# A change to a kernel

A Trainium2 kernel in Tile for eight cores. Each change is traced through the code before it is run; then its result is given, and at the end why.

## The inputs

From the reference program:

~~~python
kernel_name = 'mk_conv_preact_d1_conv_nchw384_r2_6287c4'
_drawn_inputs = setup_float32
def setup_float32(seed: int=0):
    np.random.seed(seed)
    _w = jnp.asarray
    def _rec_inputs():
        import jax
        import jax.numpy as jnp
        _gk = jax.random.key(0)
        x = -0.0001538 + 1 * jax.random.normal(jax.random.fold_in(_gk, 1), (16, 192, 32, 32), jnp.float32)
        return x
    x = _rec_inputs()
    def _L0_conv_setup():
        import jax, jax.numpy as jnp
        import numpy as np
        DIM = 192
        DIM_HEAD = 32
        NUM_HEAD = DIM // DIM_HEAD
        SCALE = DIM_HEAD ** (-0.5)
        key = jax.random.key(0)
        k1, k2, k3, k4 = jax.random.split(key, 4)
        x = jax.random.normal(k1, (16, DIM, 32, 32), dtype=jnp.float32)
        qkv_w = jax.random.normal(k2, (3 * DIM, DIM), dtype=jnp.float32) * DIM ** (-0.5)
        proj_w = jax.random.normal(k3, (DIM, DIM), dtype=jnp.float32) * DIM ** (-0.5)
        proj_b = jax.random.normal(k4, (DIM,), dtype=jnp.float32) * 0.01
        return {'x': x, 'qkv_w': qkv_w, 'proj_w': proj_w, 'proj_b': proj_b}
    _L0_conv_all = _L0_conv_setup()
    _L0_conv_in = {k: v for k, v in _L0_conv_all.items() if k in ('qkv_w', 'proj_w', 'proj_b')}
    del _L0_conv_all
    return {'x': x, 'L0_conv_qkv_w': _L0_conv_in['qkv_w'], 'L0_conv_proj_w': _L0_conv_in['proj_w'], 'L0_conv_proj_b': _L0_conv_in['proj_b']}
def setup_float32(seed=0):
    import zlib
    import numpy as np
    out = dict(_drawn_inputs(seed))
    spreads = {}
    factors = {'L0_conv_proj_b': 6.007}
    for name, (base, spread) in spreads.items():
        noise = np.random.default_rng([zlib.crc32(name.encode()), seed]).standard_normal(out[name].shape)
        drawn = base * np.exp(spread * noise) if base else spread * noise
        out[name] = jnp.asarray(drawn.astype(out[name].dtype))
    for name, factor in factors.items():
        out[name] = (out[name] * factor).astype(out[name].dtype)
    return out
def setup_inputs():
    return {k: jnp.asarray(v).astype(jnp.bfloat16) for k, v in setup_float32(0).items()}
~~~

## The kernel

This version passes the check below.

~~~python
import numpy as np
import ml_dtypes
from concourse import mybir
from concourse.libnrt import PhysicalAddress, get_dma_mask_from_physical, logical_to_physical_core_id
BF16 = mybir.dt.bfloat16
F32 = mybir.dt.float32
ACT = mybir.ActivationFunctionType
ALU = mybir.AluOpType
AX = mybir.AxisListType
ENG = mybir.EngineType
NB = 2
H = 96
N = 1024
QC = 256
KB = 8
NG = 8
SINGLE = 43
PAIRED = ((1, 3, 5, 7),) + ((3, 5, 7),) * 4 + ((1, 5, 7),) * 2 + ((3, 5),)
UNPAIRED = tuple(tuple(k for k in range(8) if k not in p and k + 1 not in p) for p in PAIRED)
ND = tuple(3 * (len(p) + len(u)) for p, u in zip(PAIRED, UNPAIRED))
SCALE = 32 ** -0.5
EPS = 1e-5
def input_shard_spec():
    return {"x": (("core_a", "core_b", "hbm"), None, None, None)}
def _constants():
    bf = np.zeros((128, 128 + 96), np.float32)
    bf[:, 0:128] = np.eye(128)
    for j in range(3):
        bf[:, 128 + 42 * j:128 + 42 * j + (10, 10, 12)[j]] = 1.0
    g = np.zeros((128, 2 * 96 + 32), np.float32)
    for p in range(128):
        for c in range(192):
            if c // 6 == p // 4:
                g[p, c] = 1.0 / 6.0
    g[96:128, 192:224] = np.eye(32)
    return np.concatenate([bf.astype(ml_dtypes.bfloat16), g.view(ml_dtypes.bfloat16)], axis=1)
def kernel(tc, ins, outs):
    nc = tc.nc
    x, wqkv, wp, pb = (ins["x"], ins["L0_conv_qkv_w"], ins["L0_conv_proj_w"], ins["L0_conv_proj_b"])
    out = outs[0]
    cst_d = nc.inline_tensor(_constants(), name="cst")
    xv = x.rearrange("b (h p) a w -> b p h (a w)", h=2)
    outv = out.rearrange("(r b) (h p) a w -> b h p r (a w)", b=2, h=2)
    with (
        tc.sbuf_pool(name="const", bufs=1) as cp,
        tc.sbuf_pool(name="big", bufs=1) as bp,
        tc.sbuf_pool(name="work", bufs=2) as wk,
        tc.sbuf_pool(name="ptp", bufs=8) as ptp,
        tc.sbuf_pool(name="psp", bufs=4) as psp,
        tc.psum_pool(name="sps", bufs=2) as sps,
        tc.psum_pool(name="odps", bufs=1) as odps,
        tc.psum_pool(name="otps", bufs=1) as otps,
    ):
        recv = [bp.tile([H, 8, 512], BF16, name=f"recv{g}") for g in range(NG)]
        with tc.collective(
            replica_groups=[list(range(8))], shared_outs=[r[:] for r in recv], sems=NG
        ) as cc:
          with tc.manual_schedule():
            xt = [bp.tile([H, 2, N], BF16, name=f"x{b}") for b in range(NB)]
            wn = cp.tile([H, 6, 192], BF16, name="wn")
            wpn = cp.tile([H, 2, 192], BF16, name="wpn")
            cst = cp.tile([128, 224 + 448], BF16, name="cst_s")
            cbf = cst[:, 0:224]
            cg = cst[:, 224:672].bitcast(F32)
            pbt = cp.tile([H, 2], BF16, name="pbt")
            xs = [bp.tile([128, 1536], BF16, name=f"xs{b}") for b in range(NB)]
            epst = cp.tile([H, 1], F32, name="epst")
            nc.gpsimd.memset(epst[:], EPS)
            zero = cp.tile([128, 512], BF16, name="zero")
            nc.vector.memset(zero[:], 0.0)
            nc.scalar.preload_act_table_set("natural_log_exp_and_others")
            xsv = x.rearrange("b c a w -> b (c a w)").rearrange("b (p f) -> b p f", p=128)
            nc.sync.dma_start(out=xs[0][:], in_=xsv[0])
            nc.scalar.dma_start(out=cst[:], in_=cst_d[:, :])
            nc.sync.dma_start(out=wn[:].rearrange("p k c -> p (k c)"), in_=wqkv.rearrange("(p k) c -> p (k c)", p=H))
            nc.sync.dma_start(out=xt[0][:], in_=xv[0])
            nc.sync.dma_start(out=wpn[:].rearrange("p k c -> p (k c)"), in_=wp.rearrange("(p k) c -> p (k c)", p=H))
            nc.sync.dma_start(out=xs[1][:], in_=xsv[1])
            nc.sync.dma_start(out=xt[1][:], in_=xv[1])
            nc.sync.dma_start(out=pbt[:], in_=pb.rearrange("(k p) -> p k", p=H))
            ident = cbf[:H, 0:96]
            wt = cp.tile([128, 2, 576], BF16, name="wt")
            nc.gpsimd.memset(wt[H:128], 0.0)
            wpt = cp.tile([H, 2, 192], BF16, name="wpt")
            xn = [bp.tile([128, 2, N], BF16, name=f"xn{b}") for b in range(NB)]
            for b in range(NB):
                nc.gpsimd.memset(xn[b][H:128], 0.0)
            gstat = [bp.tile([128, 2, 2], F32, name=f"gs{b}") for b in range(NB)]
            bst = [bp.tile([128, 3, 6], F32, name=f"bst{b}") for b in range(NB)]
            def gn_stats(b, c):
                nc.vector.bn_stats(out=bst[b][:, c, :], in_=xs[b][:, c * 512:(c + 1) * 512])
            def gn_aggr(b, n):
                m = gstat[b][:, 0, :]
                nc.vector.bn_aggr(out=m, in_=bst[b][:, 0:n])
                nc.vector.scalar_tensor_tensor(out=m[:, 1:2], in0=m[:, 0:1], scalar=m[:, 0:1], in1=m[:, 1:2],
                                               op0=ALU.mult, op1=ALU.add)
            def gn_sums_act(b):
                junk = wk.tile([128, 2, 512], BF16, name="gnjunk", bufs=1)
                m = gstat[b][:, 1, :]
                nc.scalar.activation(out=junk[:, 0], in_=xs[b][:, 1024:1536], func=ACT.Copy, scale=1.0 / 1024, accum_out=m[:, 0:1])
                nc.scalar.activation(out=junk[:, 1], in_=xs[b][:, 1024:1536], func=ACT.Square, scale=1.0 / 32, accum_out=m[:, 1:2])
            def gn_coeffs(b):
                ps = otps.tile([H, 2, 2, 2], F32, name="oth")
                n = 2 if b == 0 else 1
                for hh in range(2):
                    nc.tensor.matmul(out=ps[:, hh, 0:n, :].rearrange("p n k -> p (n k)"), lhsT=cg[:, hh * 96:hh * 96 + 96],
                                     rhs=gstat[b][:, 0:n, :].rearrange("p n k -> p (n k)"), start=True, stop=True)
                gm = wk.tile([H, 2, 2], F32, name="gm")
                if n == 2:
                    nc.vector.tensor_reduce(out=gm[:], in_=ps[:].rearrange("p h n k -> p h k n"), axis=AX.X, op=ALU.add)
                else:
                    nc.vector.tensor_scalar(out=gm[:], in0=ps[:, :, 0, :], scalar1=1.5, scalar2=None, op0=ALU.mult)
                var = wk.tile([H, 2], F32, name="gnvar")
                for hh in range(2):
                    nc.vector.scalar_tensor_tensor(out=var[:, hh:hh + 1], in0=gm[:, hh, 0:1], scalar=gm[:, hh, 0:1],
                                                   in1=gm[:, hh, 1:2], op0=ALU.mult, op1=ALU.subtract)
                rs = wk.tile([H, 2], F32, name="gnrs")
                nc.vector.tensor_scalar(out=var[:], in0=var[:], scalar1=-1.0, scalar2=0.0, op0=ALU.mult, op1=ALU.max)
                if b == 0:
                    lg = wk.tile([H, 2], F32, name="gnln")
                    nc.scalar.activation(out=lg[:], in_=var[:], func=ACT.Ln, bias=epst[:, 0:1])
                    nc.scalar.activation(out=rs[:], in_=lg[:], func=ACT.Exp, scale=-0.5)
                else:
                    half = wk.tile([H, 2], F32, name="gnhalf")
                    nc.gpsimd.memset(half[:], -0.5)
                    nc.gpsimd.tensor_scalar(out=var[:], in0=var[:], scalar1=EPS, scalar2=None, op0=ALU.add)
                    nc.gpsimd.tensor_tensor(out=rs[:], in0=var[:], in1=half[:], op=ALU.pow)
                nb = wk.tile([H, 2], F32, name="gnnb")
                if b == 0:
                    nc.vector.scalar_tensor_tensor(out=nb[:], in0=gm[:, :, 0], scalar=-1.0, in1=rs[:], op0=ALU.mult, op1=ALU.mult)
                else:
                    nc.gpsimd.tensor_tensor(out=nb[:], in0=gm[:, :, 0], in1=rs[:], op=ALU.mult)
                    nc.gpsimd.tensor_scalar(out=nb[:], in0=nb[:], scalar1=-1.0, scalar2=None, op0=ALU.mult)
                return rs, nb
            def gn_apply(eng, b, hh, rs, nb, c0, c1):
                eng.tensor_scalar(out=xn[b][0:H, hh, c0:c1], in0=xt[b][:, hh, c0:c1],
                                  scalar1=rs[:, hh:hh + 1], scalar2=nb[:, hh:hh + 1], op0=ALU.mult, op1=ALU.add)
            kt = [[bp.tile([H, 2, QC], BF16, name=f"kt{b}_{c}") for c in range(4)] for b in range(NB)]
            qt = [[bp.tile([H, 2, QC], BF16, name=f"qt{b}_{c}") for c in range(4)] for b in range(NB)]
            vt = [[bp.tile([128, 2, 192], BF16, name=f"vt{b}_{c}") for c in range(4)] for b in range(NB)]
            def qk_mm(ps, b, c, w0):
                for hh in range(2):
                    for ch in range(2):
                        nc.tensor.matmul(out=ps[:, hh * QC:(hh + 1) * QC],
                                         lhsT=wt[:, ch, w0 + hh * 96:w0 + hh * 96 + 96],
                                         rhs=xn[b][:, ch, c * QC:(c + 1) * QC], start=ch == 0, stop=ch == 1)
            def k_item(b, c):
                ps = otps.tile([H, 512], F32, name="oth")
                qk_mm(ps, b, c, 192)
                nc.vector.tensor_copy(out=kt[b][c][:].rearrange("p h q -> p (h q)"), in_=ps[:])
            def q_item(b, c):
                ps = otps.tile([H, 512], F32, name="oth")
                qk_mm(ps, b, c, 0)
                nc.vector.tensor_copy(out=qt[b][c][:].rearrange("p h q -> p (h q)"), in_=ps[:])
            def v_item(b, pr):
                ps = otps.tile([128, 2, 256], F32, name="oth")
                for k in range(2):
                    t0 = (pr * 2 + k) * 128
                    for ch in range(2):
                        nc.tensor.matmul(out=ps[:, k, 0:192], lhsT=xn[b][:, ch, t0:t0 + 128],
                                         rhs=wt[:, ch, 384:576], start=ch == 0, stop=ch == 1)
                nc.vector.tensor_copy(out=vt[b][pr][:], in_=ps[:, :, 0:192])
            def unit(u):
                return u // 32, (u // 8) % 4, u % 8
            s_tiles, p_tiles, ps_tiles, od_tiles, at_tiles = {}, {}, {}, {}, {}
            def qk(u):
                b, c, kb = unit(u)
                st = sps.tile([128, 3, 2, QC], F32, name="sps")
                s_tiles[u] = st
                for hh in range(2):
                    for j in range(3):
                        nc.tensor.matmul(out=st[:, j, hh, :],
                                         lhsT=kt[b][kb // 2][32 * j:32 * j + 32, hh, (kb % 2) * 128:(kb % 2) * 128 + 128],
                                         rhs=qt[b][c][32 * j:32 * j + 32, hh, :], start=True, stop=True)
            def expo(u):
                pt = ptp.tile([128, 3, 2, QC], BF16, name="pt")
                p_tiles[u] = pt
                nc.scalar.activation(out=pt[:].rearrange("p a b c -> p (a b c)"),
                                     in_=s_tiles[u][:].rearrange("p a b c -> p (a b c)"), func=ACT.Exp, scale=SCALE)
            def pair_add(u):
                t = psp.tile([128, 3, 512], BF16, name="psum2")
                ps_tiles[u] = t
                nc.vector.tensor_tensor(out=t[:].rearrange("p a b -> p (a b)"),
                                        in0=p_tiles[u - 1][:].rearrange("p a b c -> p (a b c)"),
                                        in1=p_tiles[u][:].rearrange("p a b c -> p (a b c)"), op=ALU.add)
            dq = []
            dcount = {}
            def av(u):
                b, c, kb = unit(u)
                g = u // 8
                if kb == 0:
                    od_tiles[g] = odps.tile([128, 512], F32, name="od")
                    dcount[g] = 0
                od = od_tiles[g]
                v = vt[b][kb // 2]
                def d_one():
                    if dq:
                        src, j = dq.pop(0)
                        nc.tensor.matmul(out=od[96:128, :], lhsT=cbf[:, 128 + 32 * j:160 + 32 * j], rhs=src(j),
                                         start=dcount[g] == 0, stop=dcount[g] == ND[g] - 1, skip_group_check=True,
                                         tile_position=(0, 96))
                        dcount[g] += 1
                if kb in UNPAIRED[g]:
                    dq.extend((lambda j: p_tiles[u][:, j].rearrange("p a b -> p (a b)"), j) for j in range(3))
                elif kb in PAIRED[g]:
                    dq.extend((lambda j: ps_tiles[u][:, j, :], j) for j in range(3))
                for hh in range(2):
                    d_one()
                    for j in range(3):
                        h = hh * 3 + j
                        nc.tensor.matmul(out=od[32 * j:32 * j + 32, hh * QC:(hh + 1) * QC],
                                         lhsT=v[:, kb % 2, 32 * h:32 * h + 32],
                                         rhs=p_tiles[u][:, j, hh, :], start=(kb == 0 and hh == 0),
                                         stop=(kb == 7), skip_group_check=True, tile_position=(0, 32 * j))
                while kb == 7 and dq:
                    d_one()
            ods_tiles, rt_tiles, rb_tiles = {}, {}, {}
            def od_copy(g):
                t = wk.tile([128, 512], F32, name="ods")
                ods_tiles[g] = t
                nc.vector.tensor_copy(out=t[:], in_=od_tiles[g][:])
            def recip(g):
                tp = otps.tile([128, 4, 32], F32, name="oth")
                for k in range(4):
                    nc.tensor.transpose(out=tp[:, k, :], in_=ods_tiles[g][96:128, k * 128:(k + 1) * 128],
                                        identity=cg[96:128, 192:224])
                rt = wk.tile([128, 4, 3], BF16, name="rt")
                with nc.allow_low_precision(reason="bf16 softmax denominators"):
                    nc.vector.reciprocal(out=rt[:], in_=tp[:, :, 0:30:10])
                re = wk.tile([128, 4, 3, 32], BF16, name="re")
                nc.vector.tensor_copy(out=re[:], in_=rt[:].unsqueeze(3).broadcast_to([128, 4, 3, 32]))
                rt_tiles[g] = re
            def norm(g):
                rb = otps.tile([H, 512], F32, name="oth")
                rt = rt_tiles[g]
                for k in range(4):
                    nc.tensor.matmul(out=rb[:, k * 128:(k + 1) * 128],
                                     lhsT=rt[:, k].rearrange("p a b -> p (a b)"),
                                     rhs=cbf[:, 0:128], start=True, stop=True)
                at = wk.tile([H, 2, QC], BF16, name="at", bufs=3)
                at_tiles[g] = at
                nc.vector.tensor_tensor(out=at[:].rearrange("p h q -> p (h q)"), in0=ods_tiles[g][0:96, :], in1=rb[:], op=ALU.mult)
            def proj(g):
                b, c = g // 4, g % 4
                ps = otps.tile([H, 2, QC], F32, name="oth")
                for oh in range(2):
                    for ih in range(2):
                        nc.tensor.matmul(out=ps[:, oh, :], lhsT=wpt[:, ih, oh * 96:oh * 96 + 96],
                                         rhs=at_tiles[g][:, ih, :], start=ih == 0, stop=ih == 1)
                y = bp.tile([H, 2, QC], BF16, name=f"y{g}")
                for oh in range(2):
                    nc.vector.scalar_tensor_tensor(out=y[:, oh, :], in0=ps[:, oh, :], scalar=pbt[:, oh:oh + 1],
                                                   in1=xt[b][:, oh, c * QC:(c + 1) * QC], op0=ALU.add, op1=ALU.add)
                return y
            def send(g, y):
                b, c = g // 4, g % 4
                yf = y[:].rearrange("p h q -> p (h q)")
                for arm in tc.SwitchCoreId([ENG.Pool, ENG.SP], n=128):
                    base = arm.logical - arm.logical % 8
                    r = arm.logical % 8
                    if r:
                        dst = PhysicalAddress.from_phys(logical_to_physical_core_id(base))
                        cc.remote_dma(recv[g][:, r, :], yf, remote_sem=cc.sems[g], pid=dst.pnc, routing_id=dst.rid,
                                      dma_engine_mask=get_dma_mask_from_physical(arm.pa.phys, dst.phys))
                    else:
                        inc = sum(get_dma_mask_from_physical(logical_to_physical_core_id(base + k), arm.pa.phys).bit_count()
                                  for k in range(1, 8))
                        if g == 0:
                            cc.wait_entry_barrier(synchronizes=[recv[0][:]])
                        for h in range(2):
                            nc.sync.dma_start(out=outv[b, h, :, 0, c * QC:(c + 1) * QC], in_=y[:, h, :])
                        cc.wait_inc(cc.sems[g], inc, acquire=[recv[g][:]])
                        rv = recv[g][:].rearrange("p r (h q) -> p r h q", h=2)
                        for h in range(2):
                            nc.sync.dma_start(out=outv[b, h, :, 1:8, c * QC:(c + 1) * QC], in_=rv[:, 1:8, h, :])
            def copy_w(eng, ch, c0, c1, tp):
                n = (c1 - c0) // 6
                eng(out=wt[0:H, ch, c0:c1].rearrange("c (p k) -> c p k", k=6),
                    in_=tp[:, ch, 0:576].rearrange("c (k p) -> c p k", k=6)[:, c0 // 6:c1 // 6, :])
            def warm(n):
                for _ in range(n):
                    nc.tensor.matmul(out=wps[:], lhsT=zero[:, 0:128], rhs=zero[:], start=True, stop=True)
            wps = odps.tile([128, 512], F32, name="od")
            warm(9)
            tp = sps.tile([H, 3, 1024], BF16, name="sps")
            gn_stats(0, 0)
            gn_sums_act(0)
            gn_stats(0, 1)
            gn_aggr(0, 2)
            for ch in range(2):
                for k in range(6):
                    nc.tensor.transpose(out=tp[:, ch, k * 96:(k + 1) * 96], in_=wn[:, k, ch * 96:(ch + 1) * 96],
                                        identity=ident)
            for ch in range(2):
                copy_w(nc.scalar.copy, ch, 0, 384, tp)
            rs, nb = gn_coeffs(0)
            warm(7)
            gn_apply(nc.vector, 0, 0, rs, nb, 0, 256)
            nc.scalar.activation(out=xn[0][0:H, 1, 0:256], in_=xt[0][:, 1, 0:256], func=ACT.Identity, scale=rs[:, 1:2], bias=nb[:, 1:2])
            for ch in range(2):
                copy_w(nc.scalar.copy, ch, 384, 576, tp)
            pk = [sps.tile([H, 512], F32, name="sps") for _ in range(2)]
            qk_mm(pk[0], 0, 0, 192)
            qk_mm(pk[1], 0, 0, 0)
            warm(3)
            nc.scalar.copy(out=kt[0][0][:].rearrange("p h q -> p (h q)"), in_=pk[0][:])
            gn_apply(nc.vector, 0, 0, rs, nb, 256, 512)
            gn_apply(nc.vector, 0, 1, rs, nb, 256, 512)
            nc.vector.tensor_copy(out=qt[0][0][:, 0, :], in_=pk[1][:, 0:256])
            nc.scalar.copy(out=qt[0][0][:, 1, :], in_=pk[1][:, 256:512])
            for hh in range(2):
                gn_apply(nc.vector, 0, hh, rs, nb, 512, 1024)
            def wp_item():
                tp2 = otps.tile([H, 2, 192], BF16, name="oth")
                for k in range(2):
                    for ch in range(2):
                        nc.tensor.transpose(out=tp2[:, ch, k * 96:(k + 1) * 96], in_=wpn[:, k, ch * 96:(ch + 1) * 96],
                                            identity=ident)
                for ch in range(2):
                    nc.vector.tensor_copy(out=wpt[:, ch, :].rearrange("c (p k) -> c p k", k=2),
                                          in_=tp2[:, ch, :].rearrange("c (k p) -> c p k", k=2))
            items = {}
            def at_period(i, f, *a):
                items.setdefault(i, []).append((f, a))
            for i, it in ((0, (k_item, 0, 1)), (1, (v_item, 0, 0)), (2, (k_item, 0, 2)), (3, (k_item, 0, 3)),
                          (4, (v_item, 0, 1)), (5, (q_item, 0, 1)), (6, (v_item, 0, 2)), (7, (wp_item,)),
                          (8, (v_item, 0, 3)), (10, (q_item, 0, 2)), (15, (q_item, 0, 3))):
                at_period(i, *it)
            for k in range(3):
                at_period(5 + k, gn_stats, 1, k)
            at_period(8, gn_aggr, 1, 3)
            for i in (1, 2):
                at_period(i, warm, 2)
            co = {}
            def coeffs1():
                co[1] = gn_coeffs(1)
            def apply1(hh):
                gn_apply(nc.gpsimd, 1, hh, co[1][0], co[1][1], 0, N)
            at_period(9, coeffs1)
            at_period(9, apply1, 0)
            at_period(9, apply1, 1)
            for i, it in ((16, (k_item, 1, 0)), (17, (q_item, 1, 0)), (18, (k_item, 1, 1)), (23, (k_item, 1, 2)),
                          (24, (k_item, 1, 3)), (25, (v_item, 1, 0)), (26, (v_item, 1, 1)),
                          (31, (v_item, 1, 2)), (32, (q_item, 1, 1)), (33, (v_item, 1, 3)), (41, (q_item, 1, 2)), (47, (q_item, 1, 3))):
                at_period(i, *it)
            NU = NG * 8
            avs = {i: [i - 3] for i in range(3, SINGLE)}
            avs.update({i: [i - 4, i - 3] for i in range(SINGLE + 1, NU - 1, 2)})
            avs.update({NU - 1: [NU - 4], NU: [NU - 3, NU - 2], NU + 1: [NU - 1]})
            qk(0)
            for i in range(NU + 2):
                if i + 1 < NU:
                    qk(i + 1)
                if i < NU:
                    expo(i)
                early = i < SINGLE
                g = i // 8 - 1
                if 8 <= i < NU and i % 8 == 3 + early:
                    recip(g)
                if early and i % 8 == 3:
                    for f, a in items.pop(i, []):
                        f(*a)
                if 8 <= i < NU and not early and i % 8 == 5:
                    send(g, proj(g))
                for u in avs.get(i, []):
                    av(u)
                    if u % 8 == 7:
                        od_copy(u // 8)
                if 8 <= i < NU and i % 8 == 4 + early:
                    norm(g)
                if early and 8 <= i and i % 8 == 6:
                    send(g, proj(g))
                for f, a in items.pop(i, []):
                    f(*a)
                if 0 < i <= NU and (i - 1) % 8 in PAIRED[(i - 1) // 8]:
                    pair_add(i - 1)
            recip(NG - 1)
            norm(NG - 1)
            send(NG - 1, proj(NG - 1))
~~~

## The check

Each version is built for the chip and then run in the instruction-level simulator with its race detector on. The run must end, and the outputs must be finite and agree with the reference within bounds. A version can fail by a data race, a semaphore race, a deadlock, NaN or inf, wrong values, a read of memory that it has not written, or a refusal by the build. The simulator fills memory that was never written with NaN and refuses most reads of bytes that still belong to an earlier tile. Tile gives a tile its slot at its first write; tiles of one tag take their slots in the order in which the code first writes them, while other ready work may be reordered; a deadlock over slots is found when the kernel is built.

## Change 1, to the kernel above

~~~diff
--- before.py
+++ after.py
@@ -1,6 +1,6 @@
 import numpy as np
 import ml_dtypes
-from concourse import mybir
+from concourse import bass, mybir
 from concourse.libnrt import PhysicalAddress, get_dma_mask_from_physical, logical_to_physical_core_id
 BF16 = mybir.dt.bfloat16
 F32 = mybir.dt.float32
@@ -20,6 +20,7 @@
 ND = tuple(3 * (len(p) + len(u)) for p, u in zip(PAIRED, UNPAIRED))
 SCALE = 32 ** -0.5
 EPS = 1e-5
+LIMIT = 78.0
 def input_shard_spec():
     return {"x": (("core_a", "core_b", "hbm"), None, None, None)}
 def _constants():
@@ -65,6 +66,12 @@
             pbt = cp.tile([H, 2], BF16, name="pbt")
             xs = [bp.tile([128, 1536], BF16, name=f"xs{b}") for b in range(NB)]
             epst = cp.tile([H, 1], F32, name="epst")
+            ones = cp.tile([H, 128], F32, name="ones")
+            mask = cp.tile([H, 3], F32, name="mask")
+            nc.gpsimd.memset(ones[:], 1.0)
+            nc.gpsimd.memset(mask[:], 0.0)
+            for j in range(3):
+                nc.gpsimd.memset(mask[32 * j:32 * j + 32, j:j + 1], 1.0)
             nc.gpsimd.memset(epst[:], EPS)
             zero = cp.tile([128, 512], BF16, name="zero")
             nc.vector.memset(zero[:], 0.0)
@@ -135,31 +142,60 @@
             def gn_apply(eng, b, hh, rs, nb, c0, c1):
                 eng.tensor_scalar(out=xn[b][0:H, hh, c0:c1], in0=xt[b][:, hh, c0:c1],
                                   scalar1=rs[:, hh:hh + 1], scalar2=nb[:, hh:hh + 1], op0=ALU.mult, op1=ALU.add)
-            kt = [[bp.tile([H, 2, QC], BF16, name=f"kt{b}_{c}") for c in range(4)] for b in range(NB)]
-            qt = [[bp.tile([H, 2, QC], BF16, name=f"qt{b}_{c}") for c in range(4)] for b in range(NB)]
-            vt = [[bp.tile([128, 2, 192], BF16, name=f"vt{b}_{c}") for c in range(4)] for b in range(NB)]
+            kta = bp.tile([H, NB, 2, N], BF16, name="kta")
+            qta = bp.tile([H, NB, 2, N], BF16, name="qta")
+            vta = bp.tile([128, NB, 2, KB, 96], BF16, name="vta")
+            ata = bp.tile([H, 2, NB, 2, N], BF16, name="ata")
+            kmax = bp.tile([H, NB, 4], F32, name="kmax")
+            qmax = bp.tile([H, NB, 4], F32, name="qmax")
+            scales = bp.tile([128, 10], F32, name="scales")
             def qk_mm(ps, b, c, w0):
                 for hh in range(2):
                     for ch in range(2):
                         nc.tensor.matmul(out=ps[:, hh * QC:(hh + 1) * QC],
                                          lhsT=wt[:, ch, w0 + hh * 96:w0 + hh * 96 + 96],
                                          rhs=xn[b][:, ch, c * QC:(c + 1) * QC], start=ch == 0, stop=ch == 1)
+            def absmax_dve(src, mx, b, c):
+                nc.vector.tensor_reduce(out=mx[:, b, c:c + 1], in_=src, axis=AX.X, op=ALU.max, apply_absolute_value=True)
+            def absmax(dst, mx, b, c):
+                v = dst[:, b, :, c * QC:(c + 1) * QC]
+                nc.vector.tensor_reduce(out=mx[:, b, c:c + 1], in_=v, axis=AX.XY, op=ALU.max, apply_absolute_value=True)
             def k_item(b, c):
                 ps = otps.tile([H, 512], F32, name="oth")
                 qk_mm(ps, b, c, 192)
-                nc.vector.tensor_copy(out=kt[b][c][:].rearrange("p h q -> p (h q)"), in_=ps[:])
+                nc.vector.tensor_copy(out=kta[:, b, :, c * QC:(c + 1) * QC], in_=ps[:].rearrange("p (h q) -> p h q", h=2))
+                absmax(kta, kmax, b, c)
             def q_item(b, c):
                 ps = otps.tile([H, 512], F32, name="oth")
                 qk_mm(ps, b, c, 0)
-                nc.vector.tensor_copy(out=qt[b][c][:].rearrange("p h q -> p (h q)"), in_=ps[:])
-            def v_item(b, pr):
+                nc.vector.tensor_copy(out=qta[:, b, :, c * QC:(c + 1) * QC], in_=ps[:].rearrange("p (h q) -> p h q", h=2))
+                absmax(qta, qmax, b, c)
+            def bound_mm(ps, b, c, k0, k1):
+                n = k1 - k0
+                prod = wk.tile([H, 3, n], F32, name=f"prod{n}")
+                nc.vector.scalar_tensor_tensor(out=prod[:], in0=mask[:].unsqueeze(2).broadcast_to([H, 3, n]),
+                                               scalar=qmax[:, b, c:c + 1],
+                                               in1=kmax[:, b, k0:k1].unsqueeze(1).broadcast_to([H, 3, n]),
+                                               op0=ALU.mult, op1=ALU.mult)
+                nc.tensor.matmul(out=ps, lhsT=ones[:], rhs=prod[:].rearrange("p a b -> p (a b)"), start=True, stop=True)
+            def bound_scale(ps, col):
+                mx = wk.tile([128, 1], F32, name="bmax")
+                nc.vector.tensor_reduce(out=mx[:], in_=ps, axis=AX.X, op=ALU.max)
+                nc.vector.tensor_scalar(out=scales[:, col:col + 1], in0=mx[:], scalar1=LIMIT / SCALE, scalar2=SCALE,
+                                        op0=ALU.is_lt, op1=ALU.mult)
+            def v_item(b, pr, *bounds):
                 ps = otps.tile([128, 2, 256], F32, name="oth")
                 for k in range(2):
                     t0 = (pr * 2 + k) * 128
                     for ch in range(2):
                         nc.tensor.matmul(out=ps[:, k, 0:192], lhsT=xn[b][:, ch, t0:t0 + 128],
                                          rhs=wt[:, ch, 384:576], start=ch == 0, stop=ch == 1)
-                nc.vector.tensor_copy(out=vt[b][pr][:], in_=ps[:, :, 0:192])
+                for col, c, k0, k1 in bounds:
+                    bound_mm(ps[:, 0, 192:192 + 3 * (k1 - k0)], b, c, k0, k1)
+                nc.vector.tensor_copy(out=vta[:, b, :, 2 * pr:2 * pr + 2, :].rearrange("p h k c -> p k h c"),
+                                      in_=ps[:, :, 0:192].rearrange("p k (h c) -> p k h c", h=2))
+                for col, c, k0, k1 in bounds:
+                    bound_scale(ps[:, 0, 192:192 + 3 * (k1 - k0)], col)
             def unit(u):
                 return u // 32, (u // 8) % 4, u % 8
             s_tiles, p_tiles, ps_tiles, od_tiles, at_tiles = {}, {}, {}, {}, {}
@@ -170,13 +206,15 @@
                 for hh in range(2):
                     for j in range(3):
                         nc.tensor.matmul(out=st[:, j, hh, :],
-                                         lhsT=kt[b][kb // 2][32 * j:32 * j + 32, hh, (kb % 2) * 128:(kb % 2) * 128 + 128],
-                                         rhs=qt[b][c][32 * j:32 * j + 32, hh, :], start=True, stop=True)
+                                         lhsT=kta[32 * j:32 * j + 32, b, hh, kb * 128:kb * 128 + 128],
+                                         rhs=qta[32 * j:32 * j + 32, b, hh, c * QC:(c + 1) * QC], start=True, stop=True)
             def expo(u):
                 pt = ptp.tile([128, 3, 2, QC], BF16, name="pt")
                 p_tiles[u] = pt
+                b, c, kb = unit(u)
+                col = min(kb // 2, 2) if u < 8 else 2 + c if b == 0 else 6 + c
                 nc.scalar.activation(out=pt[:].rearrange("p a b c -> p (a b c)"),
-                                     in_=s_tiles[u][:].rearrange("p a b c -> p (a b c)"), func=ACT.Exp, scale=SCALE)
+                                     in_=s_tiles[u][:].rearrange("p a b c -> p (a b c)"), func=ACT.Exp, scale=scales[:, col:col + 1])
             def pair_add(u):
                 t = psp.tile([128, 3, 512], BF16, name="psum2")
                 ps_tiles[u] = t
@@ -192,7 +230,6 @@
                     od_tiles[g] = odps.tile([128, 512], F32, name="od")
                     dcount[g] = 0
                 od = od_tiles[g]
-                v = vt[b][kb // 2]
                 def d_one():
                     if dq:
                         src, j = dq.pop(0)
@@ -207,9 +244,8 @@
                 for hh in range(2):
                     d_one()
                     for j in range(3):
-                        h = hh * 3 + j
                         nc.tensor.matmul(out=od[32 * j:32 * j + 32, hh * QC:(hh + 1) * QC],
-                                         lhsT=v[:, kb % 2, 32 * h:32 * h + 32],
+                                         lhsT=vta[:, b, hh, kb, 32 * j:32 * j + 32],
                                          rhs=p_tiles[u][:, j, hh, :], start=(kb == 0 and hh == 0),
                                          stop=(kb == 7), skip_group_check=True, tile_position=(0, 32 * j))
                 while kb == 7 and dq:
@@ -219,8 +255,9 @@
                 t = wk.tile([128, 512], F32, name="ods")
                 ods_tiles[g] = t
                 nc.vector.tensor_copy(out=t[:], in_=od_tiles[g][:])
-            def recip(g):
-                tp = otps.tile([128, 4, 32], F32, name="oth")
+            def recip(g, bounds=()):
+                tpb = otps.tile([128, 512], F32, name="oth")
+                tp = tpb[:, 0:128].rearrange("p (k d) -> p k d", k=4)
                 for k in range(4):
                     nc.tensor.transpose(out=tp[:, k, :], in_=ods_tiles[g][96:128, k * 128:(k + 1) * 128],
                                         identity=cg[96:128, 192:224])
@@ -230,6 +267,9 @@
                 re = wk.tile([128, 4, 3, 32], BF16, name="re")
                 nc.vector.tensor_copy(out=re[:], in_=rt[:].unsqueeze(3).broadcast_to([128, 4, 3, 32]))
                 rt_tiles[g] = re
+                for n, (b, c, col) in enumerate(bounds):
+                    bound_mm(tpb[:, 128 + 16 * n:140 + 16 * n], b, c, 0, 4)
+                    bound_scale(tpb[:, 128 + 16 * n:140 + 16 * n], col)
             def norm(g):
                 rb = otps.tile([H, 512], F32, name="oth")
                 rt = rt_tiles[g]
@@ -237,16 +277,17 @@
                     nc.tensor.matmul(out=rb[:, k * 128:(k + 1) * 128],
                                      lhsT=rt[:, k].rearrange("p a b -> p (a b)"),
                                      rhs=cbf[:, 0:128], start=True, stop=True)
-                at = wk.tile([H, 2, QC], BF16, name="at", bufs=3)
-                at_tiles[g] = at
-                nc.vector.tensor_tensor(out=at[:].rearrange("p h q -> p (h q)"), in0=ods_tiles[g][0:96, :], in1=rb[:], op=ALU.mult)
-            def proj(g):
+                b, c = g // 4, g % 4
+                nc.vector.tensor_tensor(out=ata[:, 0, b, :, c * QC:(c + 1) * QC],
+                                        in0=ods_tiles[g][0:96, :].rearrange("p (h q) -> p h q", h=2),
+                                        in1=rb[:].rearrange("p (h q) -> p h q", h=2), op=ALU.mult)
+            def proj(g, slot):
                 b, c = g // 4, g % 4
                 ps = otps.tile([H, 2, QC], F32, name="oth")
                 for oh in range(2):
                     for ih in range(2):
                         nc.tensor.matmul(out=ps[:, oh, :], lhsT=wpt[:, ih, oh * 96:oh * 96 + 96],
-                                         rhs=at_tiles[g][:, ih, :], start=ih == 0, stop=ih == 1)
+                                         rhs=ata[:, bass.ds(slot, 1), b, ih, c * QC:(c + 1) * QC], start=ih == 0, stop=ih == 1)
                 y = bp.tile([H, 2, QC], BF16, name=f"y{g}")
                 for oh in range(2):
                     nc.vector.scalar_tensor_tensor(out=y[:, oh, :], in0=ps[:, oh, :], scalar=pbt[:, oh:oh + 1],
@@ -299,17 +340,25 @@
             nc.scalar.activation(out=xn[0][0:H, 1, 0:256], in_=xt[0][:, 1, 0:256], func=ACT.Identity, scale=rs[:, 1:2], bias=nb[:, 1:2])
             for ch in range(2):
                 copy_w(nc.scalar.copy, ch, 384, 576, tp)
+            gn_apply(nc.vector, 0, 0, rs, nb, 256, 512)
+            gn_apply(nc.vector, 0, 1, rs, nb, 256, 512)
             pk = [sps.tile([H, 512], F32, name="sps") for _ in range(2)]
             qk_mm(pk[0], 0, 0, 192)
+            nc.scalar.copy(out=kta[:, 0, :, 0:QC], in_=pk[0][:].rearrange("p (h q) -> p h q", h=2))
+            absmax_dve(pk[0][:], kmax, 0, 0)
             qk_mm(pk[1], 0, 0, 0)
-            warm(3)
-            nc.scalar.copy(out=kt[0][0][:].rearrange("p h q -> p (h q)"), in_=pk[0][:])
-            gn_apply(nc.vector, 0, 0, rs, nb, 256, 512)
-            gn_apply(nc.vector, 0, 1, rs, nb, 256, 512)
-            nc.vector.tensor_copy(out=qt[0][0][:, 0, :], in_=pk[1][:, 0:256])
-            nc.scalar.copy(out=qt[0][0][:, 1, :], in_=pk[1][:, 256:512])
-            for hh in range(2):
-                gn_apply(nc.vector, 0, hh, rs, nb, 512, 1024)
+            nc.scalar.copy(out=qta[:, 0, :, 0:QC], in_=pk[1][:].rearrange("p (h q) -> p h q", h=2))
+            absmax_dve(pk[1][:], qmax, 0, 0)
+            pk1 = otps.tile([H, 512], F32, name="oth")
+            qk_mm(pk1, 0, 1, 192)
+            nc.scalar.copy(out=kta[:, 0, :, QC:2 * QC], in_=pk1[:].rearrange("p (h q) -> p h q", h=2))
+            warm(2)
+            bound_mm(wps[:, 0:3], 0, 0, 0, 1)
+            absmax_dve(pk1[:], kmax, 0, 1)
+            bound_scale(wps[:, 0:3], 0)
+            nc.scalar.activation(out=xn[0][0:H, 1, 512:1024], in_=xt[0][:, 1, 512:1024], func=ACT.Identity,
+                                 scale=rs[:, 1:2], bias=nb[:, 1:2])
+            gn_apply(nc.vector, 0, 0, rs, nb, 512, 1024)
             def wp_item():
                 tp2 = otps.tile([H, 2, 192], BF16, name="oth")
                 for k in range(2):
@@ -322,9 +371,9 @@
             items = {}
             def at_period(i, f, *a):
                 items.setdefault(i, []).append((f, a))
-            for i, it in ((0, (k_item, 0, 1)), (1, (v_item, 0, 0)), (2, (k_item, 0, 2)), (3, (k_item, 0, 3)),
-                          (4, (v_item, 0, 1)), (5, (q_item, 0, 1)), (6, (v_item, 0, 2)), (7, (wp_item,)),
-                          (8, (v_item, 0, 3)), (10, (q_item, 0, 2)), (15, (q_item, 0, 3))):
+            for i, it in ((0, (v_item, 0, 0, (1, 0, 1, 2))), (1, (k_item, 0, 2)), (2, (k_item, 0, 3)),
+                          (3, (v_item, 0, 1, (2, 0, 2, 4))), (4, (q_item, 0, 1)), (5, (v_item, 0, 2)),
+                          (6, (v_item, 0, 3, (3, 1, 0, 4))), (7, (wp_item,)), (10, (q_item, 0, 2)), (15, (q_item, 0, 3))):
                 at_period(i, *it)
             for k in range(3):
                 at_period(5 + k, gn_stats, 1, k)
@@ -340,9 +389,55 @@
             at_period(9, apply1, 0)
             at_period(9, apply1, 1)
             for i, it in ((16, (k_item, 1, 0)), (17, (q_item, 1, 0)), (18, (k_item, 1, 1)), (23, (k_item, 1, 2)),
-                          (24, (k_item, 1, 3)), (25, (v_item, 1, 0)), (26, (v_item, 1, 1)),
-                          (31, (v_item, 1, 2)), (32, (q_item, 1, 1)), (33, (v_item, 1, 3)), (41, (q_item, 1, 2)), (47, (q_item, 1, 3))):
+                          (24, (k_item, 1, 3)), (25, (v_item, 1, 0)), (26, (v_item, 1, 1, (6, 0, 0, 4))),
+                          (31, (v_item, 1, 2)), (32, (q_item, 1, 1)), (33, (v_item, 1, 3)), (34, (q_item, 1, 2)),
+                          (39, (q_item, 1, 3))):
                 at_period(i, *it)
+            bounds = {12: [(0, 2, 4)], 20: [(0, 3, 5)], 36: [(1, 1, 7), (1, 2, 8)], 43: [(1, 3, 9)]}
+            projs = {47: 0, 49: 1, 53: 5, 54: 2, 55: 3, 57: 4, 61: 6}
+            flag = cp.tile([1, 1], mybir.dt.int32, name="flag")
+            def fallback():
+                qf = qta[:].rearrange("p b h n -> p (b h n)")
+                kf = kta[:].rearrange("p b h n -> p (b h n)")
+                vf = vta[:].rearrange("p b h k c -> p (b h k c)")
+                af = ata[:, 1].rearrange("p b h n -> p (b h n)")
+                with tc.For_i(0, 2 * NB, 1) as bh, tc.For_i(0, KB, 1) as qb:
+                    q0 = bh * N + qb * 128
+                    fq = cp.tile([H, 128], BF16, name="fq")
+                    fk = cp.tile([H, N], BF16, name="fk")
+                    fv = cp.tile([128, KB * 96], BF16, name="fv")
+                    nc.vector.tensor_copy(out=fq[:], in_=qf[:, bass.ds(q0, 128)])
+                    nc.vector.tensor_copy(out=fk[:], in_=kf[:, bass.ds(bh * N, N)])
+                    nc.vector.tensor_copy(out=fv[:], in_=vf[:, bass.ds(bh * (KB * 96), KB * 96)])
+                    fp = cp.tile([128, N], BF16, name="fp")
+                    fx = cp.tile([128, N], BF16, name="fx")
+                    oo = otps.tile([H, 512], F32, name="oth")
+                    st = sps.tile([128, 3, 512], F32, name="sps")
+                    for j in range(3):
+                        r = slice(32 * j, 32 * j + 32)
+                        for k in range(2):
+                            nc.tensor.matmul(out=st[:, k, :], lhsT=fq[r, :],
+                                             rhs=fk[r, k * 512:(k + 1) * 512], start=True, stop=True)
+                        sv = st[:, 0:2, :].rearrange("p a b -> p (a b)")
+                        nm = wk.tile([128, 1], F32, name="fnm")
+                        nc.vector.tensor_reduce(out=nm[:], in_=sv, axis=AX.X, op=ALU.max)
+                        nc.vector.tensor_scalar(out=nm[:], in0=nm[:], scalar1=-SCALE, scalar2=None, op0=ALU.mult)
+                        den = wk.tile([128, 1], F32, name="fden")
+                        pv = fp[:]
+                        nc.scalar.activation(out=pv, in_=sv, func=ACT.Exp, scale=SCALE, bias=nm[:, 0:1], accum_out=den[:, 0:1])
+                        nc.vector.reciprocal(out=den[:], in_=den[:])
+                        nc.vector.tensor_scalar(out=pv, in0=pv, scalar1=den[:, 0:1], scalar2=None, op0=ALU.mult)
+                        tb = st[:, 2, :].bitcast(BF16)
+                        for k in range(KB):
+                            nc.tensor.transpose(out=tb[:, k * 128:(k + 1) * 128], in_=pv[:, k * 128:(k + 1) * 128],
+                                                identity=cbf[:, 0:128])
+                        pxv = fx[:]
+                        nc.vector.tensor_copy(out=pxv, in_=tb)
+                        for k in range(KB):
+                            nc.tensor.matmul(out=oo[r, 0:128], lhsT=fv[:, k * 96 + 32 * j:k * 96 + 32 * j + 32],
+                                             rhs=pxv[:, k * 128:(k + 1) * 128], start=k == 0, stop=k == KB - 1,
+                                             skip_group_check=True, tile_position=(0, 32 * j))
+                    nc.vector.tensor_copy(out=af[:, bass.ds(q0, 128)], in_=oo[:, 0:128])
             NU = NG * 8
             avs = {i: [i - 3] for i in range(3, SINGLE)}
             avs.update({i: [i - 4, i - 3] for i in range(SINGLE + 1, NU - 1, 2)})
@@ -354,26 +449,32 @@
                 if i < NU:
                     expo(i)
                 early = i < SINGLE
+                if i == 45:
+                    low = wk.tile([1, 1], F32, name="low")
+                    nc.vector.tensor_reduce(out=low[:], in_=scales[0:1, :], axis=AX.X, op=ALU.min)
+                    nc.vector.tensor_scalar(out=flag[:], in0=low[:], scalar1=SCALE / 2, scalar2=None, op0=ALU.is_lt)
+                if i == 46:
+                    slot = nc.values_load(flag[0:1, 0:1], min_val=0, max_val=1)
+                    with tc.If(slot > 0, preferred_fallthrough_block=False):
+                        fallback()
                 g = i // 8 - 1
                 if 8 <= i < NU and i % 8 == 3 + early:
-                    recip(g)
+                    recip(g, bounds.get(i, ()))
                 if early and i % 8 == 3:
                     for f, a in items.pop(i, []):
                         f(*a)
-                if 8 <= i < NU and not early and i % 8 == 5:
-                    send(g, proj(g))
+                if i in projs:
+                    send(projs[i], proj(projs[i], slot))
                 for u in avs.get(i, []):
                     av(u)
                     if u % 8 == 7:
                         od_copy(u // 8)
                 if 8 <= i < NU and i % 8 == 4 + early:
                     norm(g)
-                if early and 8 <= i and i % 8 == 6:
-                    send(g, proj(g))
                 for f, a in items.pop(i, []):
                     f(*a)
                 if 0 < i <= NU and (i - 1) % 8 in PAIRED[(i - 1) // 8]:
                     pair_add(i - 1)
             recip(NG - 1)
             norm(NG - 1)
-            send(NG - 1, proj(NG - 1))
+            send(NG - 1, proj(NG - 1, slot))
~~~

### Trace

1. Hunks in order.
- `bass` import; `LIMIT = 78.0`.
- `ones` [96,128] and `mask` [96,3], F32, set by GpSimd.
- `kt`, `qt`, `vt`, `at` become whole tiles `kta`, `qta`, `vta`, `ata`; `kmax`, `qmax`, `scales` are new.
- `absmax`, `absmax_dve`, `bound_mm`, `bound_scale` are new; `v_item` and `recip` take bounds, placed in spare columns of their "oth" bank.
- `expo` reads its scale from `scales[:, col:col + 1]`.
- `norm` writes `ata[:, 0]`; `proj` reads `ata[:, bass.ds(slot, 1)]`.
- The prelude is reordered and gains `pk1` (tag "oth") and a bound in `wps`.
- The item table moves; `bounds`, `projs`, `flag`, `fallback` are new.
- The loop gains the flag at 45, the load and `tc.If` at 46; sends all come from 47 on.

2. Columns of `scales`: is each written before `expo` reads it? Column 0: prelude, read at i=0,1. Column 1: `v_item` of period 0, read at 2,3. Column 2: period 3, read at 4 to 7. Column 3: period 6, read at 8. Column 4: `recip` at 12, read at 16. Column 5: 20, read at 24. Column 6: period 26, read at 32. Columns 7 and 8: 36, read at 40 and 48. Column 9: 43, read at 56. Does `recip` run at those trips? While early, `i % 8 == 4` gives 12, 20, 28, 36; at 43 `early` is false and 43 % 8 = 3. Every key of `bounds` is met.

3. Inputs of the bounds. Chunks 0 and 1 of `kmax[0]` come from `absmax_dve` on `pk[0]` and `pk1`, 2 and 3 from periods 1 and 2; column 2 uses k 2:4 at period 3. `qmax` of image 0: prelude, 4, 10, 15, against bounds at prelude/0/3, 6, 12, 20. Image 1: `kmax` at 16, 18, 23, 24 and `qmax[1,0]` at 17 precede 26; `qmax` at 32, 34 precede 36; 39 precedes 43. All written.

4. New tiles `kta`, `qta`, `vta`. `qk(2)` runs at i=1: chunk 1 of `kta` is from the prelude. `qk(4)` at 3 needs chunk 2, from period 1. `qk(6)` at 5 needs chunk 3, from period 2. `qk(8)` at 7 needs q chunk 1, from period 4. `qk(40)` at 39 needs period 32; `qk(48)` at 47 needs 34; `qk(56)` at 55 needs 39. `av(2)` at 5 needs `v_item(0,1)`, at 3; `av(4)` at 7 needs 5; `av(6)` at 9 needs 6. The flat indices match: `vta[:, b, hh, kb, 32j..]` is head 3hh+j, as the copy's split of 192 into h and c stores it.

5. Prelude inputs. `pk1` needs `xn[0]` columns 256:512, both halves; the two `gn_apply` calls now precede it. Columns 512:1024 are written by ScalarE for half 1 and VectorE for half 0 before `k_item(0,2)`. `pk[1]` takes the "sps" slot of `tp`, whose last reads, `copy_w(..., 384, 576, tp)`, precede it. `pk1` takes "oth" after `gn_coeffs`. The readers of `pk` and `pk1` are all written before the next tile of their tag. No cycle.

6. Does a bound's matmul spoil its bank? The Trainium skill's PSUM page says that `first_mm` clears has_written bits over the bank, not data. In `v_item` the four accumulating matmuls have ended before `bound_mm`, columns 192:198 or 192:204 lie under 256, and no later matmul adds there. In `recip` the transposes have ended and columns 128:156 are free. In `wps` only `warm` follows, with `start=True`, and `od` is first written at i=3, after the warms of periods 1 and 2. The open `od` group lies in another bank. PE against VectorE on one bank: Tile orders same-bank pairs within a tensor.

7. Operands. `bound_mm` has F32 on both sides, K=96, M=128, N=3n. `scalar_tensor_tensor` takes three SBUF inputs starting at partition 0. `mask` is zeroed whole, then set at partitions 0, 32, 64. GpSimd touches SBUF only. ScalarE accepts a [128,1] pointer scale. `rhs` in `proj` is [96,1,256] against an output of [96,256]: the element counts agree, 256.

8. Which value does a column hold? `is_lt` then `mult` gives SCALE when the bound is under 78/0.1768 = 441, else 0. Normalised x against weights of variance 1/192 gives q and k near unit variance. The largest of 512 magnitudes is about 3.2; 32 · 3.2 · 3.2 is about 330, and with four chunks the maximum is somewhat more, with a spread of about 10 per sum. It stays below 441, so the scale is SCALE and exp sees what it saw. A bound over 441 would give exp(0), and `fallback` would rewrite the result.

9. Flag and slot. All ten columns are written by 43; at 45 the minimum SCALE is not below SCALE/2, so `flag` is 0 in int32. `slot` is set at 46 and first used at 47. With slot 0, `proj` reads `ata[:, 0]`. Norms fall at 13, 21, 29, 37, 44, 52, 60 and the tail; projections at 47:0, 49:1, 53:5, 54:2, 55:3, 57:4, 61:6, tail 7. Each follows its norm. `ata[:, 1]` stays unwritten, and slot 0 does not touch it.

10. Could the `If` starve a tag? At 46 `qk(47)` and `expo(46)` are issued before it. "sps" holds 46 and 47; `st` takes the slot of 46, whose only reader precedes the block, while 47 keeps its own. "oth" is free, since `norm(4)` ran at 44. `od` is not used in `fallback`. The body reads `fq`, `fk`, `fv` after writing them; `oo[:, 0:128]` is filled over 96 partitions by j=0..2; `tb` is [128,1024] bf16 in one bank.

11. Collective. The send order 0,1,5,2,3,4,6,7 is the same on every core, each group has its own semaphore and `recv` tile, and g=0, with the entry barrier, is still first. No send crosses the `If`. `y{g}` names stay separate.

12. Space. `ata` is 16 KiB, the fallback tiles about 8 KiB, `ones` 0.5 KiB, less 3 KiB of `at`. `recv` 64, `ptp` 24, `psp` 12, q/k/v 22 and the rest come to about 190 KiB of the roughly 208 usable. PSUM remains 6+1+1 banks.

13. Weighing. No read precedes its write, no bank is overbooked and no wait lacks its increment. The riskiest access is `ata[:, bass.ds(slot, 1), ...]`, whose second half is unwritten; `op0=ALU.is_lt` on the minimum at 45 holds slot at 0. Remaining doubt lies with the builder's handling of the loops inside the `If`. The forecast is a pass.

Verdict before the run: it passes the check (chance of passing: 77 in 100).

### Result

The version passed the check.

## Why change 1 passed

A near version deadlocked:

~~~text
concourse.bass_interp.DeadlockException: Deadlock detected!
Tile sps_1411 (needed by I-1379, BassTileConditionalBlock from kernel.py::451) is waiting for a slot of tag 'sps' (without tag= or offset=, a tile's tag is its name) of pool 'sps' (bufs=2); only 1 of that tag's slots is held (by sps_1356), but this control-flow block can't start until as many are free as its body uses.
If the tiles on a line above must be live at the same time, raise bufs= for their tag or give some of them another tag.
Core 0, ins I-1499, InstMatmult from kernel.py::232 deadlocked waiting for instruction I-1379, BassTileConditionalBlock from kernel.py::451 to start in instruction I-1499
[cut]
~~~

From that version to this one (the hunks that bear on the fault; 4 others are left out):

~~~diff
--- before.py
+++ after.py
@@ -403,8 +410,10 @@
                     nc.vector.tensor_copy(out=fk[:], in_=kf[:, bass.ds(bh * N, N)])
                     nc.vector.tensor_copy(out=fv[:], in_=vf[:, bass.ds(bh * (KB * 96), KB * 96)])
+                    fp = cp.tile([128, N], BF16, name="fp")
+                    fx = cp.tile([128, N], BF16, name="fx")
                     oo = otps.tile([H, 512], F32, name="oth")
+                    st = sps.tile([128, 3, 512], F32, name="sps")
                     for j in range(3):
                         r = slice(32 * j, 32 * j + 32)
-                        st = sps.tile([128, 3, 512], F32, name="sps")
                         for k in range(2):
                             nc.tensor.matmul(out=st[:, k, :], lhsT=fq[r, :],
~~~

The riskiest place is the block `tc.If(slot > 0, ...)` at i == 46. "sps" has two slots. At that trip `qk(47)` has been issued, and its tile is read by `expo(47)` only after the block. `expo(46)` precedes the block, so exactly one slot can come free.

In this version `st = sps.tile([128, 3, 512], F32, name="sps")` stands before `for j in range(3)`. The body therefore uses one "sps" slot, the one `expo(46)` releases.

In the near version the same line stood inside the loop. Three tiles then rotated over both slots, so the body used two. The message states the rule: the block "can't start until as many are free as its body uses". One slot was held by `sps_1356`, likely the tile of `qk(47)`. Its reader comes after the block, so neither could proceed. I-1499, a matmul, waited for the block I-1379 in turn.

The other PSUM tag used in the body is "oth": one `oo`, with `norm(4)` at 44 its last earlier user. "od" is not used there. The block's demand is counted when Tile builds, whatever `flag` would hold, so the near version gave no program.

On a chip. No chip run of this version is shown, and a pass in the simulator leaves that open.

The trace in hindsight. Step 10 decided it: "`st` takes the slot of 46, whose only reader precedes the block, while 47 keeps its own". It did not state the message's rule that the block waits for all its body's slots.

False: step 6, "columns 192:198 or 192:204": the period 0 call `(1, 0, 1, 2)` has k1 - k0 = 1, hence 192:195; the conclusion stands. Step 9, "first used at 47": `tc.If(slot > 0, ...)` already uses `slot` at 46, right after the load; 47 is its first use in a projection, and the conclusion stands. Step 13, "The riskiest access is `ata[:, bass.ds(slot, 1), ...]`": the tight place was the "sps" count of step 10.

The pass settles step 13's doubt about building loops inside the `If`. Step 8's bound of about 330 was an estimate; the result does not show which `slot` was taken, and the fallback path is not shown to have run.

To carry over. When a change puts a conditional block into a software-pipelined loop, count for each pool tag the slots its body uses against those free at that trip, leaving out tiles whose readers come after the block. A tile call inside an unrolled loop in the body can use every slot of its tag.
